# First full version of the fused two-layer kernel: adapter products, routed LoRA, token mixing and head FFN, hand-synchronised over five engines

A Trainium2 kernel in raw Bass, reviewed for correctness before it was run.

## The reference

~~~python
import numpy as np
import jax
import jax.numpy as jnp
def _softmax(x, axis=-1):
    return jax.nn.softmax(x, axis=axis)
def _gelu(x):
    return jax.nn.gelu(x, approximate=True)
def _silu(x):
    return jax.nn.silu(x)
def _sigmoid(x):
    return jax.nn.sigmoid(x)
def _layernorm(x, axis=-1, eps=1e-05):
    m = jnp.mean(x, axis=axis, keepdims=True)
    v = jnp.var(x, axis=axis, keepdims=True)
    return (x - m) / jnp.sqrt(v + eps)
def _scatter_add(tgt, idx, src, axis=0):
    return tgt.at[idx].add(src)
def _segment_sum(src, seg, n):
    return jax.ops.segment_sum(src, seg, n)
kernel_name = 'mk_adaln_ffn_d2_seqx_r4_25aa64'
def setup_inputs(seed: int=0):
    np.random.seed(seed)
    _w = jnp.asarray
    def _rec_inputs():
        import jax
        import jax.numpy as jnp
        _rk = jax.random.key(seed)
        x = -7.109e-05 + 0.9999 * jax.random.normal(jax.random.fold_in(_rk, 1), (32, 64, 1024), jnp.float32)
        _lenS = 64 - jax.random.randint(jax.random.fold_in(_rk, 7), (32,), 0, max(1, 64 // 4) + 1, jnp.int32)
        _lenS2 = 64 - jax.random.randint(jax.random.fold_in(_rk, 8), (32,), 0, max(1, 64 // 4) + 1, jnp.int32)
        itok_B_0_15 = jax.random.randint(jax.random.fold_in(_rk, 11), (32,), 0, 16, jnp.int32)
        return (x, itok_B_0_15)
    x, itok_B_0_15 = _rec_inputs()
    def _L0_cond_setup():
        import jax, jax.numpy as jnp
        import numpy as np
        MAX_LORAS = 16
        IN, OUT = (1024, 1024)
        B, S = (8, 512)
        key = jax.random.key(seed)
        k1, k2, k3 = jax.random.split(key, 3)
        x = jax.random.normal(k1, (B, S, IN), dtype=jnp.float32)
        adapter_ids = jax.random.randint(k2, (B,), 0, MAX_LORAS)
        weight = jax.random.normal(k3, (MAX_LORAS, OUT, IN), dtype=jnp.float32) * 0.02
        return {'x': x, 'adapter_ids': adapter_ids, 'weight': weight}
    _L0_cond_all = _L0_cond_setup()
    _L0_cond_in = {k: v for k, v in _L0_cond_all.items() if k in ('weight',)}
    del _L0_cond_all
    def _L0_ffn_setup():
        import jax, jax.numpy as jnp
        import numpy as np
        B, S, D, O, E, R = (2, 1024, 1024, 1024, 8, 16)
        TOP_K = 2
        SCALING = 32.0 / 16.0
        key = jax.random.key(seed)
        k = jax.random.split(key, 6)
        x = jax.random.normal(k[0], (B, S, D), dtype=jnp.float32)
        W_base = jax.random.normal(k[1], (O, D), dtype=jnp.float32) * 0.02
        b_base = jax.random.normal(k[2], (O,), dtype=jnp.float32) * 0.02
        W_router = jax.random.normal(k[3], (E, D), dtype=jnp.float32) * 0.01
        lora_A = jax.random.normal(k[4], (E, R, D), dtype=jnp.float32) * (1.0 / np.sqrt(D))
        lora_B = jax.random.normal(k[5], (E, O, R), dtype=jnp.float32) * 0.02
        return {'x': x, 'W_base': W_base, 'b_base': b_base, 'W_router': W_router, 'lora_A': lora_A, 'lora_B': lora_B}
    _L0_ffn_all = _L0_ffn_setup()
    _L0_ffn_in = {k: v for k, v in _L0_ffn_all.items() if k in ('W_base', 'b_base', 'W_router', 'lora_A', 'lora_B')}
    del _L0_ffn_all
    def _L1_cond_setup():
        import jax, jax.numpy as jnp
        import numpy as np
        B, C, T = (64, 64, 1024)
        S, D = (16, 64)
        key = jax.random.key(seed)
        k1, k2, k3 = jax.random.split(key, 3)
        x = jax.random.normal(k1, (B, C, T), dtype=jnp.float32)
        condition = jax.random.randint(k2, (B,), 0, S, dtype=jnp.int64)
        bound = float(np.sqrt(6.0 / C))
        weights = jax.random.uniform(k3, (S, C, D), dtype=jnp.float32, minval=-bound, maxval=bound)
        return {'x': x, 'condition': condition, 'weights': weights}
    _L1_cond_all = _L1_cond_setup()
    _L1_cond_in = {k: v for k, v in _L1_cond_all.items() if k in ('weights',)}
    del _L1_cond_all
    def _L1_ffn_setup():
        import jax, jax.numpy as jnp
        import numpy as np
        B, L, H, Dh, M = (4, 512, 16, 64, 256)
        D = H * Dh
        key = jax.random.key(seed)
        kx, ku, kd, kp = jax.random.split(key, 4)
        x = jax.random.normal(kx, (B, L, D), dtype=jnp.float32)
        up = jax.random.normal(ku, (H, Dh, M), dtype=jnp.float32)
        down = jax.random.normal(kd, (H, M, Dh), dtype=jnp.float32)
        perm = jax.random.permutation(kp, D)
        return {'x': x, 'up': up, 'down': down, 'perm': perm}
    _L1_ffn_all = _L1_ffn_setup()
    _L1_ffn_in = {k: v for k, v in _L1_ffn_all.items() if k in ('up', 'down', 'perm')}
    del _L1_ffn_all
    return {'x': x, 'itok_B_0_15': itok_B_0_15, 'L0_cond_weight': _L0_cond_in['weight'], 'L0_ffn_W_base': _L0_ffn_in['W_base'], 'L0_ffn_b_base': _L0_ffn_in['b_base'], 'L0_ffn_W_router': _L0_ffn_in['W_router'], 'L0_ffn_lora_A': _L0_ffn_in['lora_A'], 'L0_ffn_lora_B': _L0_ffn_in['lora_B'], 'L1_cond_weights': _L1_cond_in['weights'], 'L1_ffn_up': _L1_ffn_in['up'], 'L1_ffn_down': _L1_ffn_in['down'], 'L1_ffn_perm': _L1_ffn_in['perm']}
def reference(x, itok_B_0_15, L0_cond_weight, L0_ffn_W_base, L0_ffn_b_base, L0_ffn_W_router, L0_ffn_lora_A, L0_ffn_lora_B, L1_cond_weights, L1_ffn_up, L1_ffn_down, L1_ffn_perm):
    import jax
    import jax.numpy as jnp
    def _L0_cond_ref(x, adapter_ids, weight):
        import jax, jax.numpy as jnp
        import numpy as np
        MAX_LORAS = 16
        IN, OUT = (1024, 1024)
        B, S = (8, 512)
        w = weight[adapter_ids]
        return jnp.einsum('bsi,boi->bso', x, w)
    def _L0_ffn_ref(x, W_base, b_base, W_router, lora_A, lora_B):
        import jax, jax.numpy as jnp
        import numpy as np
        B, S, D, O, E, R = (2, 1024, 1024, 1024, 8, 16)
        TOP_K = 2
        SCALING = 32.0 / 16.0
        d = x.shape[-1]
        n_experts = W_router.shape[0]
        xf = x.reshape(-1, d)
        logits = xf @ W_router.T
        probs = jax.nn.softmax(logits, axis=-1)
        topk_p, topk_i = jax.lax.top_k(probs, TOP_K)
        topk_p = topk_p / jnp.sum(topk_p, axis=-1, keepdims=True)
        w = jnp.sum(jax.nn.one_hot(topk_i, n_experts, dtype=xf.dtype) * topk_p[..., None], axis=1)
        h = jnp.einsum('td,erd->ter', xf, lora_A)
        lora_out = jnp.einsum('ter,eor,te->to', h, lora_B, w) * SCALING
        base = x @ W_base.T + b_base
        return base + lora_out.reshape(x.shape[:-1] + (W_base.shape[0],))
    def _L1_cond_ref(x, condition, weights):
        import jax, jax.numpy as jnp
        import numpy as np
        B, C, T = (64, 64, 1024)
        S, D = (16, 64)
        W = weights[condition]
        return jnp.einsum('bct,bcd->bdt', x, W)
    def _L1_ffn_ref(x, up, down, perm):
        import jax, jax.numpy as jnp
        import numpy as np
        B, L, H, Dh, M = (4, 512, 16, 64, 256)
        D = H * Dh
        b, l, Dm = x.shape
        h, d = (up.shape[0], up.shape[1])
        unperm = jnp.argsort(perm)
        t = x.reshape(b * l, Dm)
        t = t[:, perm]
        t = t.reshape(b * l, h, d)
        t = jnp.einsum('bhd,hdm->bhm', t, up)
        t = jax.nn.gelu(t, approximate=False)
        t = jnp.einsum('bhm,hmd->bhd', t, down)
        t = t.reshape(b * l, h * d)
        t = t[:, unperm]
        out = t.reshape(b, l, Dm)
        return out
    x = x + _L0_ffn_ref(_L0_cond_ref(x, itok_B_0_15, L0_cond_weight), L0_ffn_W_base, L0_ffn_b_base, L0_ffn_W_router, L0_ffn_lora_A, L0_ffn_lora_B)
    x = x + _L1_ffn_ref(_L1_cond_ref(x, itok_B_0_15, L1_cond_weights), L1_ffn_up, L1_ffn_down, L1_ffn_perm)
    return x
_drawn_inputs = setup_inputs
def setup_inputs(seed=0):
    import zlib
    import numpy as np
    out = dict(_drawn_inputs(seed))
    spreads = {}
    factors = {'L0_ffn_b_base': 2.933}
    for name, (base, spread) in spreads.items():
        noise = np.random.default_rng([zlib.crc32(name.encode()), seed]).standard_normal(out[name].shape)
        drawn = base * np.exp(spread * noise) if base else spread * noise
        out[name] = jnp.asarray(drawn.astype(out[name].dtype))
    for name, factor in factors.items():
        out[name] = (out[name] * factor).astype(out[name].dtype)
    return out
~~~

## The kernel

A first version; none has passed the check yet.

The kernel runs both layers in one pass with raw semaphores. It works through sixteen sequence pairs of adapter products, collected four pairs to a group, while the previous group goes through the base, LoRA, mixing and FFN steps. The feature permutation is folded into indirect row gathers of `w_base`, `lora_b`, the bias and the residual, so the FFN heads sit on consecutive partitions and results scatter straight back. The up projection splits its operands into float32r leading and residual parts to keep precision. Setup overlaps the transposes of the base weights with the first four pairs.

~~~python
from contextlib import ExitStack
import concourse.bass as bass
from concourse import mybir
F32 = mybir.dt.float32
F32R = mybir.dt.float32r
I32 = mybir.dt.int32
ALU = mybir.AluOpType
ACT = mybir.ActivationFunctionType
AX_X = mybir.AxisListType.X
P = 128
SEQS, TOK, D = 32, 64, 1024
IDS = 16
EXPERTS, RANK = 8, 16
HEADS, HD, HIDDEN = 16, 64, 256
ER = EXPERTS * RANK
AR = ER + EXPERTS
KT = D // P
PAIRS = SEQS // 2
GP = 4
GROUPS = PAIRS // GP
GT = GP * P
STEPS = KT
RING = 4
XBUF = 4
HALF = D // 2
SIGN_BIG = -3.0e38
def build(nc, xT, ids, adapters, w_base, b_base, lora_a_router, lora_b, mix, up, down, perm, out):
    ctx = ExitStack()
    with ctx:
        def sb(name, shape, dt=F32):
            return ctx.enter_context(nc.sbuf_tensor(name, shape, dt))
        def sem(name):
            return ctx.enter_context(nc.semaphore(name))
        ring = sb("ring", [P, RING, 2, D])
        base_t = sb("base_t", [P, KT, D])
        c_t = sb("c_t", [P, 2, KT, GT])
        c_pair = sb("c_pair", [P, KT, P])
        c_tok = sb("c_tok", [P, D])
        up_hi = sb("up_hi", [P, HEADS, HIDDEN], F32R)
        up_lo = sb("up_lo", [P, HEADS, HIDDEN], F32R)
        down_sb = sb("down_sb", [P, HEADS, 2, HD])
        x_in = sb("x_in", [P, 2, KT, P])
        ar_sb = sb("ar_sb", [P, KT, AR])
        b_t = sb("b_t", [P, D])
        xres = sb("xres", [P, XBUF, GT])
        y_split = sb("y_split", [P, 2, GT], F32R)
        act_sb = sb("act_sb", [P, 4, GT])
        x1_tok = sb("x1_tok", [P, GT])
        mix_sb = sb("mix_sb", [P, GP, P])
        hw_t = sb("hw_t", [P, 2, GT])
        ident = sb("ident", [P, P])
        bias = sb("bias", [P, KT])
        ids_sb = sb("ids_sb", [1, SEQS], I32)
        perm_sb = sb("perm_sb", [P, KT], I32)
        row_in = sb("row_in", [P, KT], I32)
        row_out = sb("row_out", [P, KT], I32)
        rank_sb = sb("rank_sb", [P, EXPERTS])
        h_l = sb("h_l", [P, AR])
        hw = sb("hw", [P, ER])
        m1 = sb("m1", [P, 1])
        m2 = sb("m2", [P, 1])
        best = sb("best", [P, 2])
        gap = sb("gap", [P, 1])
        th = sb("th", [P, 1])
        score = sb("score", [P, EXPERTS])
        first = sb("first", [P, EXPERTS])
        second = sb("second", [P, EXPERTS])
        rest = sb("rest", [P, EXPERTS])
        wt = sb("wt", [P, 2])
        mixw = sb("mixw", [P, EXPERTS])
        up_raw = c_t[:, 1, :, :].rearrange("p k t -> p (k t)").rearrange("p (h m) -> p h m", h=HEADS)
        base_rows = act_sb[:, :, :].rearrange("p a t -> p (a t)").rearrange("p (b i) -> p b i", b=2)
        b_rows = c_tok[:, :].rearrange("p (j e) -> p j e", j=KT)
        def bank(name):
            return ctx.enter_context(nc.psum_tensor(name, [P, GT], F32))
        acc = [bank("acc0"), bank("acc1")]
        c_ps, tr_ps, y_ps = bank("c_ps"), bank("tr_ps"), bank("y_ps")
        u_ps = [bank("u_ps0"), bank("u_ps1")]
        d_ps = bank("d_ps")
        ids_in, perm_in, ar_in, up_in, down_in = (sem(n) for n in ("ids_in", "perm_in", "ar_in", "up_in", "down_in"))
        b_in, bias_in = sem("b_in"), sem("bias_in")
        base_in = [sem(f"base_in{i}") for i in range(2)]
        x_in_in = [sem(f"x_in_in{i}") for i in range(2)]
        slot_in = [sem(f"slot_in{i}") for i in range(RING)]
        xres_in = [sem(f"xres_in{i}") for i in range(XBUF)]
        stored = [sem(f"stored{i}") for i in range(XBUF)]
        mix_in = sem("mix_in")
        consts, ident_ok, rows_ok, row_step = sem("consts"), sem("ident_ok"), sem("rows_ok"), sem("row_step")
        setup_tr, setup_ev, up_hi_ok, up_ok = sem("setup_tr"), sem("setup_ev"), sem("up_hi_ok"), sem("up_ok")
        block_done, c_tok_ok, c_tr_done, c_pair_ok, c_t_ok = (
            sem(n) for n in ("block_done", "c_tok_ok", "c_tr_done", "c_pair_ok", "c_t_ok"))
        router_done, gap_ok, tanh_ok, chain, hw_ok, hw_tr_done, hw_t_ok = (
            sem(n) for n in ("router_done", "gap_ok", "tanh_ok", "chain", "hw_ok", "hw_tr_done", "hw_t_ok"))
        c_done, x1_ok, t_done, x1_tok_ok, y_done, y_hi_ok, y_ok = (
            sem(n) for n in ("c_done", "x1_ok", "t_done", "x1_tok_ok", "y_done", "y_hi_ok", "y_ok"))
        u_done, act_ok, d_done, fin_ok = (sem(n) for n in ("u_done", "act_ok", "d_done", "fin_ok"))
        x_rows = xT.rearrange("d (g t) -> (d g) t", t=GT)
        out_rows = out.rearrange("d (g t) -> (d g) t", t=GT)
        bias_rows = b_base.rearrange("(d a) -> d a", a=1)
        block = ctx.enter_context(nc.Block())
        @block.sync
        def _(sp):
            sp.dma_start(ids_sb[:, :], ids.rearrange("(a s) -> a s", a=1)).then_inc(ids_in, 16)
            sp.dma_start(perm_sb[:, :], perm).then_inc(perm_in, 16)
            sp.wait_ge(ids_in, 16)
            def load_pair(q, half):
                tokens = xT[:, bass.ds(q * P, P)].rearrange("(k p) t -> p k t", p=P)
                sp.dma_start(x_in[:, half, :, :], tokens).then_inc(x_in_in[half], 16)
                chosen = [sp.value_load(ids_sb[0:1, bass.ds(2 * q + z, 1)], min_val=0, max_val=IDS - 1)
                          for z in range(2)]
                for k in range(KT):
                    slot = k % RING
                    if not (isinstance(q, int) and q == 0 and k < RING):
                        sp.wait_ge(block_done, q * KT + k - RING + 1)
                    for z in range(2):
                        sp.dma_start(ring[:, slot, z, :],
                                     adapters[bass.ds(chosen[z], 1), k * P:(k + 1) * P, :]
                                     .rearrange("a p o -> p (a o)")).then_inc(slot_in[slot], 16)
            load_pair(0, 0)
            load_pair(1, 1)
            with sp.Fori(1, PAIRS // 2) as t:
                for half in range(2):
                    sp.wait_ge(block_done, (t * 2 + half - 1) * KT)
                    load_pair(t * 2 + half, half)
        @block.gpsimd
        def _(pool):
            pool.memset(ident[:, :], 0.0).then_inc(ident_ok, 1)
            pool.wait_ge(ident_ok, 1)
            pool.affine_select(out=ident[:, :], in_=ident[:, :], compare_op=ALU.not_equal, fill=1.0, base=0,
                               pattern=[[-1, P]], channel_multiplier=1).then_inc(ident_ok, 1)
            pool.iota(rank_sb[:, :], pattern=[[-1, EXPERTS]], base=EXPERTS, channel_multiplier=0,
                      allow_small_or_imprecise_dtypes=True).then_inc(consts, 1)
            pool.memset(mix_sb[:, :, :], 0.0).then_inc(consts, 1)
            def gather(dst, table, rows, signal):
                pool.indirect_dma_start(dst, None, table, bass.IndirectOffsetOnAxis(ap=rows, axis=0)) \
                    .then_inc(signal, 16)
            pool.wait_ge(perm_in, 16)
            for j in range(KT):
                gather(b_rows[:, j, :], lora_b, perm_sb[:, j:j + 1], b_in)
            for j in range(KT):
                gather(bias[:, j:j + 1], bias_rows, perm_sb[:, j:j + 1], bias_in)
            pool.wait_ge(rows_ok, 2)
            def next_row(rows, j, n):
                pool.tensor_scalar(rows[:, j:j + 1], rows[:, j:j + 1], 1, None, ALU.add).then_inc(row_step, 1)
                pool.wait_ge(row_step, n + 1)
            for j in range(KT):
                if j >= 2:
                    pool.wait_ge(setup_tr, j)
                gather(base_rows[:, j % 2, :], w_base, perm_sb[:, j:j + 1], base_in[j % 2])
                if j >= KT - XBUF:
                    s = j - (KT - XBUF)
                    next_row(row_in, s, s)
                    gather(xres[:, s, :], x_rows, row_in[:, s:s + 1], xres_in[s])
            def keep_pair(q, parity, place):
                pool.wait_ge(c_pair_ok, q * 2 + 2)
                pool.tensor_copy(c_t[:, bass.ds(parity, 1), :, place * P:(place + 1) * P]
                                 .rearrange("p a k t -> p (a k) t"), c_pair[:, :, :]).then_inc(c_t_ok, 1)
            def store(g, j):
                next_row(row_out, j, (g * STEPS + j) * 2 + XBUF)
                pool.wait_ge(fin_ok, g * STEPS + j + 1)
                pool.indirect_dma_start(out_rows, bass.IndirectOffsetOnAxis(ap=row_out[:, j:j + 1], axis=0),
                                        xres[:, j % XBUF, :], None).then_inc(stored[j % XBUF], 16)
            def refill(g, j):
                b = j % XBUF
                pool.wait_ge(stored[b], (g * (STEPS // XBUF) + j // XBUF + 1) * 16)
                nj = (j + XBUF) % STEPS
                next_row(row_in, nj, (g * STEPS + j) * 2 + XBUF + 1)
                gather(xres[:, b, :], x_rows, row_in[:, nj:nj + 1], xres_in[b])
            for q in range(GP):
                keep_pair(q, 0, q)
            with pool.Fori(0, GROUPS - 1) as g:
                for j in range(STEPS):
                    if j % 2 == 1:
                        keep_pair(g * GP + GP + j // 2, (g + 1) % 2, j // 2)
                    store(g, j)
                    refill(g, j)
            g = GROUPS - 1
            for j in range(STEPS):
                store(g, j)
                if j < STEPS - XBUF:
                    refill(g, j)
            for b in range(XBUF):
                pool.wait_ge(stored[b], GROUPS * (STEPS // XBUF) * 16)
        @block.tensor
        def _(pe):
            def transposes(dst, srcs, signal):
                for i, src in enumerate(srcs):
                    last = pe.transpose(dst[i // 4][:, (i % 4) * P:(i % 4 + 1) * P], src, ident[:, :])
                last.then_inc(signal, 1)
            def adapter_block(q, k):
                slot = k % RING
                use = q * (KT // RING) + k // RING
                pe.wait_ge(slot_in[slot], use * 32 + 32)
                for h in range(2):
                    for z in range(2):
                        last = pe.matmul(acc[h][z * TOK:(z + 1) * TOK, :], x_half[:, k, z * TOK:(z + 1) * TOK],
                                         ring[:, slot, z, h * HALF:(h + 1) * HALF],
                                         start=(k == 0), stop=(k == KT - 1), skip_group_check=True)
                last.then_inc(block_done, 1)
            x_half = None
            def adapter_blocks(q, place, ks):
                nonlocal x_half
                x_half = x_in[:, place % 2, :, :]
                for k in ks:
                    if k == 0:
                        uses = (q - place % 2) // 2 if isinstance(q, int) else None
                        pe.wait_ge(x_in_in[place % 2], (uses + 1) * 16 if uses is not None
                                   else x_uses(place) * 16)
                        if not (isinstance(q, int) and q == 0):
                            pe.wait_ge(c_pair_ok, q * 2)
                    adapter_block(q, k)
            group = [0]
            def x_uses(place):
                return group[0] * (GP // 2) + GP // 2 + place // 2 + 1
            def turn(q):
                pe.wait_ge(c_tok_ok, q * 2 + 2)
                transposes(acc, [c_tok[:, k * P:(k + 1) * P] for k in range(KT)], c_tr_done)
            def router(q, s=None):
                pe.wait_ge(c_pair_ok, q * 2 + 2)
                if s is not None:
                    pe.wait_ge(x1_tok_ok, s)
                for k in range(KT):
                    last = pe.matmul(tr_ps[:, 0:AR], c_pair[:, k, :], ar_sb[:, k, :],
                                     start=(k == 0), stop=(k == KT - 1))
                last.then_inc(router_done, 1)
            def turn_hw(q):
                pe.wait_ge(hw_ok, q + 1)
                pe.transpose(tr_ps[:, 0:P], hw[:, :], ident[:, :]).then_inc(hw_tr_done, 1)
            def base(j, parity, ks):
                for k in ks:
                    pe.matmul(c_ps[:, :], base_t[:, k, j * P:(j + 1) * P], one(c_t[:, bass.ds(parity, 1), k, :]),
                              start=(k == 0), stop=False)
            def one(ap):
                return ap.rearrange("p a t -> p (a t)")
            def lora(g, j):
                if j == 0:
                    pe.wait_ge(hw_t_ok, g * GP + GP)
                pe.matmul(c_ps[:, :], b_t[:, j * P:(j + 1) * P], one(hw_t[:, bass.ds(g % 2, 1), :]),
                          start=False, stop=True).then_inc(c_done, 1)
            def to_tokens(g, j):
                pe.wait_ge(x1_ok, g * STEPS + j + 1)
                if j % 2 == 0 and not (isinstance(g, int) and g == GROUPS - 1 and j > 0):
                    pe.wait_ge(hw_t_ok, g * GP + GP + j // 2)
                elif j > 0:
                    pe.wait_ge(x1_tok_ok, g * STEPS + j)
                transposes([tr_ps], [xres[:, j % XBUF, p * P:(p + 1) * P] for p in range(GP)], t_done)
            def mix_tokens(g, j):
                pe.wait_ge(x1_tok_ok, g * STEPS + j + 1)
                if j == 0:
                    pe.wait_ge(mix_in, (g * 2 * GP + 2 * GP) * 16)
                for p in range(GP):
                    last = pe.matmul(y_ps[:, p * P:(p + 1) * P], x1_tok[:, p * P:(p + 1) * P], mix_sb[:, p, :],
                                     start=True, stop=True)
                last.then_inc(y_done, 1)
            def up_half(g, j, head):
                s = g * STEPS + j
                if head == 0:
                    pe.wait_ge(y_ok, s + 1)
                for m in range(2):
                    if head == 1:
                        pe.wait_ge(act_ok, s * 4 + m + 1)
                    for w in (up_hi, up_lo):
                        last = pe.matmul(u_ps[m][:, :], w[:, 2 * j + head, m * P:(m + 1) * P],
                                         y_split[:, head, :], start=(w is up_hi), stop=(w is up_lo))
                    last.then_inc(u_done, 1)
            def down_heads(g, j):
                pe.wait_ge(act_ok, (g * STEPS + j) * 4 + 4)
                for m in range(2):
                    for head in range(2):
                        last = pe.matmul(d_ps[head * HD:(head + 1) * HD, :], down_sb[:, 2 * j + head, m, :],
                                         act_sb[:, 2 * head + m, :], start=(m == 0), stop=(m == 1),
                                         skip_group_check=True)
                last.then_inc(d_done, 1)
            pe.wait_ge(ident_ok, 2)
            pe.wait_ge(b_in, KT * 16)
            transposes(u_ps, [b_rows[:, j, :] for j in range(KT)], setup_tr)
            def turn_base(j):
                pe.wait_ge(base_in[j % 2], (j // 2 + 1) * 16)
                pe.wait_ge(setup_ev, 2 * j + 2)
                transposes(u_ps, [base_rows[:, j % 2, k * P:(k + 1) * P] for k in range(KT)], setup_tr)
            adapter_blocks(0, 0, range(KT))
            turn_base(0)
            turn_base(1)
            for q in range(1, GP):
                turn(q - 1)
                turn_base(2 * q)
                if q == 1:
                    pe.wait_ge(ar_in, 16)
                else:
                    pe.wait_ge(hw_t_ok, q - 1)
                router(q - 1)
                adapter_blocks(q, q, range(KT))
                turn_hw(q - 1)
                turn_base(2 * q + 1)
            turn(GP - 1)
            pe.wait_ge(hw_t_ok, GP - 1)
            router(GP - 1)
            pe.wait_ge(setup_ev, 2 * KT + 2)
            pe.wait_ge(c_t_ok, GP)
            base(0, 0, range(KT))
            turn_hw(GP - 1)
            pe.wait_ge(up_ok, 1)
            pe.wait_ge(down_in, 16)
            def steps(g, more):
                group[0] = g
                for j in range(STEPS):
                    place = j // 2
                    q = g * GP + GP + place
                    ks = range(0, KT // 2) if j % 2 == 0 else range(KT // 2, KT)
                    if j > 0:
                        up_half(g, j - 1, 0)
                        if j % 2 == 0 and more:
                            turn(q - 1)
                            up_half(g, j - 1, 1)
                            router(q - 1, g * STEPS + j)
                            base(j, g % 2, range(KT))
                            turn_hw(q - 1)
                        else:
                            base(j, g % 2, range(0, KT // 2))
                            up_half(g, j - 1, 1)
                            base(j, g % 2, range(KT // 2, KT))
                        down_heads(g, j - 1)
                    lora(g, j)
                    if more:
                        adapter_blocks(q, place, ks[0:1])
                    to_tokens(g, j)
                    if more:
                        adapter_blocks(q, place, ks[1:2])
                    mix_tokens(g, j)
                    if more:
                        adapter_blocks(q, place, ks[2:4])
                up_half(g, STEPS - 1, 0)
                if more:
                    q = g * GP + 2 * GP - 1
                    turn(q)
                up_half(g, STEPS - 1, 1)
                if more:
                    router(q, g * STEPS + STEPS)
                    pe.wait_ge(c_t_ok, g * GP + 2 * GP)
                    base(0, (g + 1) % 2, range(KT))
                    turn_hw(q)
                down_heads(g, STEPS - 1)
            with pe.Fori(0, GROUPS - 1) as g:
                steps(g, True)
            steps(GROUPS - 1, False)
        @block.scalar
        def _(act):
            act.dma_start(up_raw[0:HD, :, :], up.rearrange("d (h m) -> d h m", h=HEADS)).then_inc(up_in, 16)
            act.dma_start(up_raw[HD:P, :, :], up.rearrange("d (h m) -> d h m", h=HEADS)).then_inc(up_in, 16)
            act.dma_start(ar_sb[:, :, :], lora_a_router.rearrange("(k p) e -> p k e", p=P)).then_inc(ar_in, 16)
            act.dma_start(down_sb[:, :, :, :], down).then_inc(down_in, 16)
            def load_mix(g):
                for p in range(GP):
                    for z in range(2):
                        e = act.value_load(ids_sb[0:1, bass.ds(g * 2 * GP + 2 * p + z, 1)],
                                           min_val=0, max_val=IDS - 1)
                        act.dma_start(mix_sb[z * TOK:(z + 1) * TOK, p, z * TOK:(z + 1) * TOK],
                                      mix[bass.ds(e, 1), :, :].rearrange("a c d -> c (a d)")).then_inc(mix_in, 16)
            act.wait_ge(ids_in, 16)
            act.wait_ge(consts, 2)
            load_mix(0)
            def out_of_acc(q):
                act.wait_ge(block_done, (q + 1) * KT)
                nc.scalar.copy(c_tok[:, 0:HALF], acc[0][:, :]).then_inc(c_tok_ok, 1)
            def turned(q):
                act.wait_ge(c_tr_done, q + 1)
                if not (isinstance(q, int) and q == 0):
                    act.wait_ge(c_t_ok, q)
                nc.scalar.copy(c_pair[:, 0:KT // 2, :], acc[0][:, :].rearrange("p (k t) -> p k t", t=P)) \
                    .then_inc(c_pair_ok, 1)
            def tanh(q):
                act.wait_ge(gap_ok, q + 1)
                nc.scalar.activation(th[:, :], gap[:, :], ACT.Tanh, scale=0.5).then_inc(tanh_ok, 1)
            def gelu(g, j, i):
                act.wait_ge(u_done, (g * STEPS + j) * 4 + i + 1)
                nc.scalar.activation(act_sb[:, i, :], u_ps[i % 2][:, :], ACT.Gelu).then_inc(act_ok, 1)
            def x1_tokens(g, j):
                act.wait_ge(t_done, g * STEPS + j + 1)
                nc.scalar.copy(x1_tok[:, :], tr_ps[:, :]).then_inc(x1_tok_ok, 1)
            def y_leading(g, j):
                act.wait_ge(y_done, g * STEPS + j + 1)
                for head in range(2):
                    nc.scalar.copy(y_split[0:HD, head, :], y_ps[head * HD:(head + 1) * HD, :]).then_inc(y_hi_ok, 1)
            act.wait_ge(up_in, 32)
            nc.scalar.copy(up_hi[:, :, :], up_raw).then_inc(up_hi_ok, 1)
            act.wait_ge(setup_tr, 1)
            nc.scalar.copy(b_t[:, 0:HALF], u_ps[0][:, :]).then_inc(setup_ev, 1)
            def base_half(j):
                act.wait_ge(setup_tr, j + 2)
                nc.scalar.copy(base_t[:, 0:KT // 2, j * P:(j + 1) * P],
                               u_ps[0][:, :].rearrange("p (k o) -> p k o", o=P)).then_inc(setup_ev, 1)
            out_of_acc(0)
            base_half(0)
            base_half(1)
            for q in range(1, GP):
                turned(q - 1)
                base_half(2 * q)
                tanh(q - 1)
                out_of_acc(q)
                base_half(2 * q + 1)
            turned(GP - 1)
            tanh(GP - 1)
            def steps(g, more):
                for j in range(STEPS):
                    q = g * GP + GP + j // 2 - 1
                    if j > 0:
                        if j % 2 == 0 and more:
                            out_of_acc(q)
                        gelu(g, j - 1, 0)
                        gelu(g, j - 1, 1)
                        if j % 2 == 0 and more:
                            turned(q)
                        gelu(g, j - 1, 2)
                        gelu(g, j - 1, 3)
                        if j % 2 == 0 and more:
                            tanh(q)
                    x1_tokens(g, j)
                    y_leading(g, j)
                q = g * GP + 2 * GP - 1
                if more:
                    load_mix(g + 1)
                    out_of_acc(q)
                gelu(g, STEPS - 1, 0)
                gelu(g, STEPS - 1, 1)
                if more:
                    turned(q)
                gelu(g, STEPS - 1, 2)
                gelu(g, STEPS - 1, 3)
                if more:
                    tanh(q)
            with act.Fori(0, GROUPS - 1) as g:
                steps(g, True)
            steps(GROUPS - 1, False)
        @block.vector
        def _(dve):
            LINKS = 13
            dve.wait_ge(perm_in, 16)
            for rows in (row_in, row_out):
                nc.vector.tensor_scalar(rows[:, :], perm_sb[:, :], GROUPS, -1, ALU.mult, ALU.add).then_inc(rows_ok, 1)
            def out_of_acc(q):
                dve.wait_ge(block_done, (q + 1) * KT)
                nc.vector.tensor_copy(c_tok[:, HALF:D], acc[1][:, :]).then_inc(c_tok_ok, 1)
            def turned(q):
                dve.wait_ge(c_tr_done, q + 1)
                if not (isinstance(q, int) and q == 0):
                    dve.wait_ge(c_t_ok, q)
                nc.vector.tensor_copy(c_pair[:, KT // 2:KT, :], acc[1][:, :].rearrange("p (k t) -> p k t", t=P)) \
                    .then_inc(c_pair_ok, 1)
            def route(q):
                n = [0]
                def link(ins):
                    n[0] += 1
                    ins.then_inc(chain, 1)
                    dve.wait_ge(chain, q * LINKS + n[0])
                logits = h_l[:, ER:AR]
                dve.wait_ge(router_done, q + 1)
                link(nc.vector.tensor_copy(h_l[:, :], tr_ps[:, 0:AR]))
                link(nc.vector.reduce_max(m1[:, :], logits, AX_X))
                link(nc.vector.scalar_tensor_tensor(out=score[:, :], in0=logits, scalar=m1[:, 0:1],
                                                    in1=rank_sb[:, :], op0=ALU.is_equal, op1=ALU.mult))
                link(nc.vector.reduce_max(best[:, 0:1], score[:, :], AX_X))
                link(nc.vector.tensor_scalar(first[:, :], score[:, :], best[:, 0:1], None, ALU.is_equal))
                link(nc.vector.scalar_tensor_tensor(out=rest[:, :], in0=first[:, :], scalar=SIGN_BIG,
                                                    in1=logits, op0=ALU.mult, op1=ALU.add))
                link(nc.vector.reduce_max(m2[:, :], rest[:, :], AX_X))
                nc.vector.tensor_tensor(gap[:, :], m1[:, :], m2[:, :], ALU.subtract).then_inc(gap_ok, 1)
                link(nc.vector.scalar_tensor_tensor(out=score[:, :], in0=rest[:, :], scalar=m2[:, 0:1],
                                                    in1=rank_sb[:, :], op0=ALU.is_equal, op1=ALU.mult))
                link(nc.vector.reduce_max(best[:, 1:2], score[:, :], AX_X))
                link(nc.vector.tensor_scalar(second[:, :], score[:, :], best[:, 1:2], None, ALU.is_equal))
                dve.wait_ge(tanh_ok, q + 1)
                nc.vector.tensor_scalar(wt[:, 0:1], th[:, :], 1.0, None, ALU.add)
                link(nc.vector.tensor_scalar(wt[:, 1:2], th[:, :], -1.0, 1.0, ALU.mult, ALU.add))
                link(nc.vector.tensor_scalar(mixw[:, :], first[:, :], wt[:, 0:1], None, ALU.mult))
                link(nc.vector.scalar_tensor_tensor(out=mixw[:, :], in0=second[:, :], scalar=wt[:, 1:2],
                                                    in1=mixw[:, :], op0=ALU.mult, op1=ALU.add))
                nc.vector.tensor_tensor(hw[:, :].rearrange("p (e r) -> p e r", r=RANK),
                                        h_l[:, 0:ER].rearrange("p (e r) -> p e r", r=RANK),
                                        mixw[:, :].rearrange("p (e a) -> p e a", a=1).broadcast_to([P, EXPERTS, RANK]),
                                        ALU.mult).then_inc(hw_ok, 1)
                assert n[0] == LINKS
            def hw_turned(q, parity, place):
                dve.wait_ge(hw_tr_done, q + 1)
                nc.vector.tensor_copy(hw_t[:, bass.ds(parity, 1), place * P:(place + 1) * P]
                                      .rearrange("p a t -> p (a t)"), tr_ps[:, 0:P]).then_inc(hw_t_ok, 1)
            def layer0_out(g, j):
                b = j % XBUF
                dve.wait_ge(c_done, g * STEPS + j + 1)
                dve.wait_ge(xres_in[b], (g * (STEPS // XBUF) + j // XBUF + 1) * 16)
                nc.vector.scalar_tensor_tensor(out=xres[:, b, :], in0=c_ps[:, :], scalar=bias[:, j:j + 1],
                                               in1=xres[:, b, :], op0=ALU.add, op1=ALU.add).then_inc(x1_ok, 1)
            def y_rest(g, j):
                dve.wait_ge(y_hi_ok, (g * STEPS + j) * 2 + 2)
                for head in range(2):
                    last = nc.vector.tensor_tensor(y_split[HD:P, head, :], y_ps[head * HD:(head + 1) * HD, :],
                                                   y_split[0:HD, head, :].bitcast(F32), ALU.subtract)
                last.then_inc(y_ok, 1)
            def result(g, j):
                b = j % XBUF
                dve.wait_ge(d_done, g * STEPS + j + 1)
                nc.vector.tensor_tensor(xres[:, b, :], d_ps[:, :], xres[:, b, :], ALU.add).then_inc(fin_ok, 1)
            dve.wait_ge(up_hi_ok, 1)
            nc.vector.tensor_tensor(up_lo[:, :, :], up_raw, up_hi[:, :, :].bitcast(F32), ALU.subtract).then_inc(up_ok, 1)
            dve.wait_ge(setup_tr, 1)
            nc.vector.tensor_copy(b_t[:, HALF:D], u_ps[1][:, :]).then_inc(setup_ev, 1)
            def base_half(j):
                dve.wait_ge(setup_tr, j + 2)
                nc.vector.tensor_copy(base_t[:, KT // 2:KT, j * P:(j + 1) * P],
                                      u_ps[1][:, :].rearrange("p (k o) -> p k o", o=P)).then_inc(setup_ev, 1)
            dve.wait_ge(consts, 2)
            out_of_acc(0)
            base_half(0)
            base_half(1)
            for q in range(1, GP):
                turned(q - 1)
                base_half(2 * q)
                route(q - 1)
                out_of_acc(q)
                hw_turned(q - 1, 0, q - 1)
                base_half(2 * q + 1)
            turned(GP - 1)
            route(GP - 1)
            hw_turned(GP - 1, 0, GP - 1)
            dve.wait_ge(bias_in, KT * 16)
            def steps(g, more):
                for j in range(STEPS):
                    q = g * GP + GP + j // 2 - 1
                    if j > 0:
                        if j % 2 == 0 and more:
                            out_of_acc(q)
                            turned(q)
                            route(q)
                            hw_turned(q, (g + 1) % 2, j // 2 - 1)
                        result(g, j - 1)
                    layer0_out(g, j)
                    y_rest(g, j)
                if more:
                    q = g * GP + 2 * GP - 1
                    out_of_acc(q)
                    turned(q)
                    route(q)
                    hw_turned(q, (g + 1) % 2, GP - 1)
                result(g, STEPS - 1)
            with dve.Fori(0, GROUPS - 1) as g:
                steps(g, True)
            steps(GROUPS - 1, False)
def kernel(x, itok_B_0_15, L0_cond_weight, L0_ffn_W_base, L0_ffn_b_base, L0_ffn_W_router, L0_ffn_lora_A,
           L0_ffn_lora_B, L1_cond_weights, L1_ffn_up, L1_ffn_down, L1_ffn_perm):
    import numpy as np
    import concourse.bacc as bacc
    from concourse.bass_utils import run_bass_kernel_spmd
    x, L0_cond_weight, lora_a, lora_b, router, up, down = (
        np.asarray(a) for a in (x, L0_cond_weight, L0_ffn_lora_A, L0_ffn_lora_B, L0_ffn_W_router, L1_ffn_up, L1_ffn_down))
    arrays = {
        "xT": x.reshape(SEQS * TOK, D).T,
        "ids": np.asarray(itok_B_0_15),
        "adapters": L0_cond_weight.transpose(0, 2, 1),
        "w_base": np.asarray(L0_ffn_W_base),
        "b_base": np.asarray(L0_ffn_b_base),
        "lora_a_router": np.concatenate([lora_a.reshape(ER, D), router], axis=0).T,
        "lora_b": lora_b.transpose(1, 0, 2).reshape(D, ER),
        "mix": np.asarray(L1_cond_weights),
        "up": up.transpose(1, 0, 2).reshape(HD, HEADS * HIDDEN),
        "down": down.reshape(HEADS, 2, P, HD).transpose(2, 0, 1, 3),
        "perm": np.asarray(L1_ffn_perm).reshape(KT, P).T,
    }
    arrays = {k: np.ascontiguousarray(a) for k, a in arrays.items()}
    nc = bacc.Bacc("TRN2", target_bir_lowering=False, num_devices=1)
    args = [nc.dram_tensor(f"{k}_dram", a.shape, mybir.dt.from_np(a.dtype), kind="ExternalInput").ap()
            for k, a in arrays.items()]
    out = nc.dram_tensor("out_dram", (D, SEQS * TOK), F32, kind="ExternalOutput").ap()
    build(nc, *args, out)
    result = run_bass_kernel_spmd(nc, [{f"{k}_dram": a for k, a in arrays.items()}], core_ids=[0])
    return result.results[0]["out_dram"].T.reshape(SEQS, TOK, D)
~~~

## The check

The check is the build for the chip, then a run in the instruction-level simulator with its race detector on. The run must end, and the outputs must be finite and agree with the reference within bounds. The ways it can end:

A. it passes
B. a data race: two accesses to the same memory (SBUF, PSUM or DRAM) that nothing orders, a PSUM bank conflict among them
C. a semaphore race: a wait that different increments can meet, or an increment or clear that is not ordered with a wait and can change what the wait sees
D. deadlock or hang: instructions wait on each other for ever, whether the build finds the cycle, the simulator stops, or the run times out
E. NaN or inf turns up in an output or on the way
F. wrong values: finite, but they differ from the reference by more than the check allows
G. a read of memory that was never written or still holds another tile's data, or an access out of bounds
H. the build refuses the kernel: no space, an operand or instruction that the hardware rules do not allow, or a check of the builder such as low-precision accumulation
I. the chip stops the program with an error

## The review, before the run

The largest risk is a wait cycle, because five in-order instruction streams share about 55 semaphores. The place that deserves the least trust is the Pool program between the setup gathers and the first `keep_pair`.

**Setup, traced with numbers.** `setup_tr` becomes 1 after the `b_rows` transposes and j+2 after `turn_base(j)`.
- Pool issues all eight `w_base` gathers first, under `if j >= 2: pool.wait_ge(setup_tr, j)`. Only afterwards does it run `for q in range(GP): keep_pair(q, 0, q)`, the first source of `c_t_ok`.
- PE runs adapter pair 0, `turn_base(0)` and `turn_base(1)`. At q=1 it runs `turn(0)`, `turn_base(2)`, `router(0)`, pair 1, `turn_hw(0)` and `turn_base(3)`. At q=2 it runs `turn(1)` and `turn_base(4)`, so `setup_tr` is 6. It then reaches `router(1)`, which waits for `c_pair_ok` 4.
- `c_pair_ok` 4 needs `turned(1)` on ACT and DVE. Both first execute `wait_ge(c_t_ok, q)` with q=1, so they need `keep_pair(0)`.
- Pool has passed j=6 and stands at j=7, waiting for `setup_tr` 7. That is `turn_base(5)`, which PE issues only at the end of q=2, after `router(1)`.

PE waits for ACT and DVE, they wait for Pool, and Pool waits for PE. Nothing else increments these semaphores. The j=7 wait cannot simply be dropped, since it protects `base_rows[:, 1]` from being overwritten before `turn_base(5)` reads it.

**A second count, at the tail.** `store` waits for `row_step` at (g·8+j)·2+5, which assumes a refill after every store. In the last group, `if j < STEPS - XBUF` skips refills from j=4. At g=3, j=4 the count is 61 and the wait is 61. At j=5 the count is 62 and the wait is 63. Pool would stop there even if setup were repaired.

**Checked and found safe.**
- SBUF: about 195,000 bytes per partition, below the roughly 208 KiB that the Trainium skill's SBUF page gives as usable. PSUM: eight one-bank tensors for eight banks.
- `ring`: refilled after `block_done` q·8+k−3. `slot_in` counts 32 per use and has no two uses in flight. `x_in` reuse waits for (q−1)·8.
- `acc`: `turn` waits for both `c_tok_ok` increments, and the next pair waits for `c_pair_ok` q·2. The two `start` groups in one bank lie in different quadrants, which the skill's PSUM page says are independent.
- `tr_ps`: guarded by `hw_t_ok`, `x1_tok_ok` or, in `turn_hw`, `hw_ok` before each PE reuse. `c_ps` and `d_ps` are ordered through `x1_ok`; `y_ps` through `y_ok`; `u_ps` through `setup_ev` 18 and then `act_ok`.
- Shared increments: ACT and DVE both raise `setup_ev`, `c_tok_ok` and `c_pair_ok`, but neither can run a round ahead, so each wait is exact.
- Aliases: `up_raw` in `c_t[:, 1]` is consumed before parity 1 is written. `base_rows` in `act_sb` and `b_rows` in `c_tok` are read before reuse, by PE order.
- `mix_sb`: zeroed before the diagonal loads, and reloaded only after `y_done` of the whole group.
- DVE scalars: the 13 `chain` links match `LINKS`, and `gap`/`th` are ordered by `gap_ok` and `tanh_ok`.
- Numerics: the weights 1±tanh(gap/2) equal twice the normalised top-two probabilities, matching scaling 2. The permuted gathers, the block-diagonal mix and the head layout match the reference. No unwritten bytes are read before the stall.

The remaining doubt is a builder refusal, for example of `(g + 1) % 2` on a loop value or of a float32r operand form.

A 1%, B 3%, C 2%, D 87%, E 1%, F 1%, G 1%, H 4%, I 0%

Forecast: D.

## The result

The version deadlocked.

~~~text
DeadlockException: Deadlock detected!
simulate(): machine quiescent with 54 timeline(s) still parked — deadlock:
  core 0 I-1171: parked on DeviceAcquire { device: Engine { engine: PE, component: WAIT_STAGE }, role: OTHER, parts: DeviceParts { mask: 65535, mode: 0 } }
  core 0 I-1171: parked on SemWait { wait: SyncWait { sync_type: semaphore, id: 135, ant_name: Some("c_pair_ok"), wait_mode: sem_ge_imm, wait_value: Some(4), wait_reg: None }, receive_overhead_ns: 29 }
  core 0 I-1172: parked on DeviceAcquire { device: Engine { engine: PE, component: WAIT_STAGE }, role: OTHER, parts: DeviceParts { mask: 65535, mode: 0 } }
  core 0 I-1173: parked on DeviceAcquire { device: Engine { engine: PE, component: WAIT_STAGE }, role: OTHER, parts: DeviceParts { mask: 65535, mode: 0 } }
  core 0 I-1174: parked on DeviceAcquire { device: Engine { engine: PE, component: WAIT_STAGE }, role: OTHER, parts: DeviceParts { mask: 65535, mode: 0 } }
  core 0 I-1175: parked on DeviceAcquire { device: Engine { engine: PE, component: WAIT_STAGE }, role: OTHER, parts: DeviceParts { mask: 65535, mode: 0 } }
  core 0 I-1176: parked on DeviceAcquire { device: Engine { engine: PE, component: WAIT_STAGE }, role: OTHER, parts: DeviceParts { mask: 65535, mode: 0 } }
  core 0 I-1177: parked on DeviceAcquire { device: Engine { engine: PE, component: WAIT_STAGE }, role: OTHER, parts: DeviceParts { mask: 65535, mode: 0 } }
  core 0 I-1178: parked on DeviceAcquire { device: Engine { engine: PE, component: WAIT_STAGE }, role: OTHER, parts: DeviceParts { mask: 65535, mode: 0 } }
  core 0 I-2597: parked on SemWait { wait: SyncWait { sync_type: semaphore, id: 136, ant_name: Some("c_t_ok"), wait_mode: sem_ge_imm, wait_value: Some(1), wait_reg: None }, receive_overhead_ns: 8 }
  core 0 I-2599: parked on DeviceAcquire { device: Engine { engine: Activation, component: WAIT_STAGE }, role: OTHER, parts: DeviceParts { mask: 65535, mode: 0 } }
  core 0 I-2601: parked on DeviceAcquire { device: Engine { engine: Activation, component: WAIT_STAGE }, role: OTHER, parts: DeviceParts { mask: 65535, mode: 0 } }
  core 0 I-2603: parked on DeviceAcquire { device: Engine { engine: Activation, component: WAIT_STAGE }, role: OTHER, parts: DeviceParts { mask: 65535, mode: 0 } }
  core 0 I-2605: parked on DeviceAcquire { device: Engine { engine: Activation, component: WAIT_STAGE }, role: OTHER, parts: DeviceParts { mask: 65535, mode: 0 } }
  core 0 I-2607: parked on DeviceAcquire { device: Engine { engine: Activation, component: WAIT_STAGE }, role: OTHER, parts: DeviceParts { mask: 65535, mode: 0 } }
[cut]
~~~

## The repair

A later version passed the same check. Against the failing version:

~~~diff
--- before.py
+++ after.py
@@ -85,7 +85,9 @@
         xres_in = [sem(f"xres_in{i}") for i in range(XBUF)]
         stored = [sem(f"stored{i}") for i in range(XBUF)]
         mix_in = sem("mix_in")
-        consts, ident_ok, rows_ok, row_step = sem("consts"), sem("ident_ok"), sem("rows_ok"), sem("row_step")
+        waited = sem("waited")
+        consts, ident_ok, rows_ok = sem("consts"), sem("ident_ok"), sem("rows_ok")
+        row_in_step, row_out_step = sem("row_in_step"), sem("row_out_step")
         setup_tr, setup_ev, up_hi_ok, up_ok = sem("setup_tr"), sem("setup_ev"), sem("up_hi_ok"), sem("up_ok")
         block_done, c_tok_ok, c_tr_done, c_pair_ok, c_t_ok = (
             sem(n) for n in ("block_done", "c_tok_ok", "c_tr_done", "c_pair_ok", "c_t_ok"))
@@ -140,34 +142,40 @@
             for j in range(KT):
                 gather(bias[:, j:j + 1], bias_rows, perm_sb[:, j:j + 1], bias_in)
             pool.wait_ge(rows_ok, 2)
-            def next_row(rows, j, n):
-                pool.tensor_scalar(rows[:, j:j + 1], rows[:, j:j + 1], 1, None, ALU.add).then_inc(row_step, 1)
-                pool.wait_ge(row_step, n + 1)
+            def next_row(rows, stepped, j, n):
+                pool.tensor_scalar(rows[:, j:j + 1], rows[:, j:j + 1], 1, None, ALU.add).then_inc(stepped, 1)
+                pool.wait_ge(stepped, n + 1)
+                on_its_own()
+            def on_its_own():
+                pool.sem_inc(waited, 1)
+            def keep_pair(q, parity, place):
+                pool.wait_ge(c_pair_ok, q * 2 + 2)
+                pool.tensor_copy(c_t[:, bass.ds(parity, 1), :, place * P:(place + 1) * P]
+                                 .rearrange("p a k t -> p (a k) t"), c_pair[:, :, :]).then_inc(c_t_ok, 1)
+            def store(g, j):
+                next_row(row_out, row_out_step, j, g * STEPS + j)
+                pool.wait_ge(fin_ok, g * STEPS + j + 1)
+                on_its_own()
+                pool.indirect_dma_start(out_rows, bass.IndirectOffsetOnAxis(ap=row_out[:, j:j + 1], axis=0),
+                                        xres[:, j % XBUF, :], None).then_inc(stored[j % XBUF], 16)
+            def refill(g, j):
+                b = j % XBUF
+                pool.wait_ge(stored[b], (g * (STEPS // XBUF) + j // XBUF + 1) * 16)
+                on_its_own()
+                nj = (j + XBUF) % STEPS
+                next_row(row_in, row_in_step, nj, g * STEPS + j + XBUF)
+                gather(xres[:, b, :], x_rows, row_in[:, nj:nj + 1], xres_in[b])
             for j in range(KT):
                 if j >= 2:
                     pool.wait_ge(setup_tr, j)
                 gather(base_rows[:, j % 2, :], w_base, perm_sb[:, j:j + 1], base_in[j % 2])
                 if j >= KT - XBUF:
                     s = j - (KT - XBUF)
-                    next_row(row_in, s, s)
+                    next_row(row_in, row_in_step, s, s)
                     gather(xres[:, s, :], x_rows, row_in[:, s:s + 1], xres_in[s])
-            def keep_pair(q, parity, place):
-                pool.wait_ge(c_pair_ok, q * 2 + 2)
-                pool.tensor_copy(c_t[:, bass.ds(parity, 1), :, place * P:(place + 1) * P]
-                                 .rearrange("p a k t -> p (a k) t"), c_pair[:, :, :]).then_inc(c_t_ok, 1)
-            def store(g, j):
-                next_row(row_out, j, (g * STEPS + j) * 2 + XBUF)
-                pool.wait_ge(fin_ok, g * STEPS + j + 1)
-                pool.indirect_dma_start(out_rows, bass.IndirectOffsetOnAxis(ap=row_out[:, j:j + 1], axis=0),
-                                        xres[:, j % XBUF, :], None).then_inc(stored[j % XBUF], 16)
-            def refill(g, j):
-                b = j % XBUF
-                pool.wait_ge(stored[b], (g * (STEPS // XBUF) + j // XBUF + 1) * 16)
-                nj = (j + XBUF) % STEPS
-                next_row(row_in, nj, (g * STEPS + j) * 2 + XBUF + 1)
-                gather(xres[:, b, :], x_rows, row_in[:, nj:nj + 1], xres_in[b])
-            for q in range(GP):
-                keep_pair(q, 0, q)
+                if j % 2 == 1 and j > 1:
+                    keep_pair(j // 2 - 1, 0, j // 2 - 1)
+            keep_pair(GP - 1, 0, GP - 1)
             with pool.Fori(0, GROUPS - 1) as g:
                 for j in range(STEPS):
                     if j % 2 == 1:
~~~

## Why

The fault is a wait cycle in setup, closed by the position of the `keep_pair` loop in the Pool program.

**Code order on each engine**
- Pool: the `w_base` gather loop runs all eight trips, with `if j >= 2: pool.wait_ge(setup_tr, j)`. Only after it comes `for q in range(GP): keep_pair(q, 0, q)`. `keep_pair` is the only code that increments `c_t_ok`.
- ACT and DVE, q=2: `turned(1)` waits for `c_tr_done` 2, then for `c_t_ok` 1 through `wait_ge(c_t_ok, q)`. Only then does it increment `c_pair_ok`.
- PE, q=2: `turn(1)`, `turn_base(4)`, `router(1)`, pair 2, `turn_hw(1)`, `turn_base(5)`.

**Counts**
- `setup_tr` is 1 after the `b_rows` transposes and j+2 after `turn_base(j)`, so it is 6 after `turn_base(4)`.
- `c_pair_ok` is 2, both increments from `turned(0)`. `router(1)` waits for q·2+2 = 4. On PE this is the first wait for the value 4; `adapter_blocks(2, …)` waits for it again later.
- Pool passes trip j=6 with `setup_tr` at 6, then waits at j=7 for 7. `turn_base(5)` would supply it, but stands after `router(1)` on PE.

So PE waits in `router(1)` for ACT and DVE. They wait in `turned(1)` for Pool's `keep_pair(0)`. Pool, still in the earlier gather loop, waits for PE's later `turn_base(5)`. No other code increments these semaphores.

The message agrees. A PE instruction is parked on `c_pair_ok` with `wait_value: Some(4)`, and another instruction on `c_t_ok` with `wait_value: Some(1)`, listed next to Activation entries. Value 1 occurs only in `turned(1)`, on ACT and on DVE. The output is cut, so Pool's wait for `setup_tr` 7 comes from the count, not from a printed line.

**What the repair does**
- The lines `if j % 2 == 1 and j > 1: keep_pair(j // 2 - 1, 0, j // 2 - 1)` and `keep_pair(GP - 1, 0, GP - 1)` break the cycle. Pair 0 is now kept after the j=3 gather, pair 1 after j=5, pair 2 after j=7, pair 3 after the loop. The copy that raises `c_t_ok` to 1 now stands before Pool's wait for `setup_tr` 4.
- The new order brings no new cycle. `keep_pair(0)` needs nothing from PE later than `turn(0)`, which comes before `turn_base(2)`. `keep_pair(1)` needs `turn(1)`, which comes before `turn_base(4)`, and the j=4 gather for that is already issued.
- This is a cure: the guards on `c_pair` and `base_rows` stay. By the same count, moving only `keep_pair(0)` ahead of the j=7 wait would break this cycle (not run).

**The second change**
- Splitting `row_step` into `row_in_step` and `row_out_step` has no part in the printed stall. It removes a later one.
- The old `store` waited for (g·8+j)·2+5, counting a refill after every store. The last group refills only for j below 4. At g=3, j=5 the count reaches 62 against a wait of 63. That stall follows from arithmetic; no run reached it.
- The new waits count each kind of step alone: g·8+j+1 for stores and g·8+j+5 for refills, the latter after four setup steps.

**Unrelated to the cycle**
- Nothing waits on `waited`, so `on_its_own` cannot release any of these waits. What its increments are for is not shown, nor whether the check would pass without them.
- Moving the definitions of `store`, `refill` and `keep_pair` upward has no effect on order by itself, beyond making `keep_pair` callable inside the loop.

## On a chip

A chip would hang too: each engine runs its own stream, and no increment would ever meet these three waits. This rests on the semaphore counts in the code and on the Trainium skill's page "Debugging Trainium Hangs", which names an unsatisfiable set of semaphore waits as a cause of kernel hangs.

## The review in hindsight

The review was right about the outcome and the cycle, and the deciding step was putting the Pool program in code order before counting. It noted that Pool "issues all eight `w_base` gathers first" and "Only afterwards" reaches the first source of `c_t_ok`, then ran `setup_tr` forward to 6 and found Pool at j=7. Two of the three semaphore values it gave for the stalled waits, `c_pair_ok` 4 and `c_t_ok` 1, are in the printed part of the tool's message.

It also saw that the j=7 wait guards `base_rows[:, 1]`, so that wait could not simply be dropped. The repair kept it and changed the order.

Its second count, 62 against 63 in the last group, matches lines that the repair replaced, although no run reached that point. It put 4% on a builder refusal; the program built and was simulated.

## What to carry to other kernels

When one in-order engine both prefetches into a small ring and drains a buffer for other engines, write each engine's setup program in order and count the semaphores to the first unmet wait on each. Check for a cycle wherever a prefetch loop whose back-pressure comes from a consumer stands wholly ahead of the only code that frees a buffer this same consumer depends on. Where a wait value is a formula over trips, check it on the last trips as well, where some of the counted increments may be skipped.
